# A change to a kernel

A Trainium2 kernel in raw Bass. Each change is traced through the code before it is run; then its result is given, and at the end why.

## The inputs

From the reference program:

~~~python
kernel_name = 'mk_adj_resnorm_d4_adj_r2_1a0648'
~~~

The reference program's inputs, by name, type and shape:

~~~text
x: float32 [3327, 64]
adj: float32 [3327, 3327]
L0_gnn_weights: float32 [4, 64, 64]
L0_gnn_bias: float32 [64]
L1_gnn_t: float32 [1]
L1_gnn_B: float32 [64, 64]
L1_gnn_W1: float32 [65, 128]
L1_gnn_b1: float32 [128]
L1_gnn_W2: float32 [128, 64]
L1_gnn_b2: float32 [64]
L2_gnn_weight: float32 [64, 64]
L2_gnn_bias: float32 [64]
L3_gnn_weight: float32 [64, 64]
L3_gnn_bias: float32 [64]
~~~

## The kernel

This version passes the check below. Parts that the changes do not touch are left out, as marked.

~~~python
import struct
from contextlib import ExitStack
import concourse.bass as bass
from concourse import mybir
F32 = mybir.dt.float32
BF16 = mybir.dt.bfloat16
U16 = mybir.dt.uint16
I32 = mybir.dt.int32
ALU = mybir.AluOpType
ACT = mybir.ActivationFunctionType
AX_X = mybir.AxisListType.X
P = 128
N = 3327
D = 64
NB = (N + P - 1) // P
# ... lines 16 to 22 stand in the diff
CUT = 100
UNIT = 128
DIAG = 128
MASK_BIAS = float(UNIT * CUT - UNIT * DIAG)
UNSCALE = 2.0 ** 27
NEAR = 0.5
# ... lines 29 to 33 left out
MIN_NORM = 1e-15
# ... lines 35 to 42 left out
NCONST = _at
SLOT = NB * P
STEP6 = 4
SLOTS6 = 8
FULL6 = NB // STEP6
REST6 = NB - FULL6 * STEP6
# ... lines 49 to 61 stand in the diff
def rs_gap(s):
    return RS_RING if s >= RS_RING else next(d for d in range(1, HB + 1) if (s - d) % HB % RS_RING == s)
def bf16_parts(v):
    parts = []
    for _ in range(3):
        u = struct.unpack("<I", struct.pack("<f", v))[0]
        u = (u + 0x7FFF + ((u >> 16) & 1)) & 0xFFFF0000
        parts.append(struct.unpack("<f", struct.pack("<I", u))[0])
        v -= parts[-1]
    return parts
ROOT_PARTS = bf16_parts(struct.unpack("<f", struct.pack("<f", ROOT))[0])
def gnn_kernel(nc, a_blocks, xt, wcat, consts, tri, out):
    with ExitStack() as ctx:
        def sb(name, shape, dt=F32):
            return ctx.enter_context(nc.sbuf_tensor(name, shape, dt))
        def sem(name):
            return ctx.enter_context(nc.semaphore(name))
        slots = sb("slots", [P, HB * SLOT])
        REGION = NB * D
        work = sb("work", [P, 5 * REGION])
        cst = sb("cst", [P, NCONST])
        tri_sb = sb("tri_sb", [P, 3, P], BF16)
        stats = sb("stats", [P, NB, 6])
        small = sb("small", [P, 8, NB])
# ... lines 86 to 88 left out
        banks = ctx.enter_context(nc.psum_tensor("banks", [P, 8, 512], F32))
# ... lines 90 to 94 left out
        a_slot = slots[:, :].rearrange("p (s j i) -> p s j i", s=HB, j=NB)
        a_flat = slots[:, :].rearrange("p (s w) -> p s w", s=HB)
        xt_sb = slots[0:D + 1, (HB - 1) * SLOT:HB * SLOT]
        def words(a, n):
            return work[:, a:a + n]
        def region(n):
            return words((n + 1) * REGION, REGION)
# ... lines 102 to 104 left out
            return halves(n)[:, h, s0 * D:(s0 + cnt) * D]
        def blocks(n):
            return region(n).rearrange("p (b c) -> p b c", c=D)
        doubled = words(0, REGION).rearrange("p (j c) -> p j c", c=D)
        wcat_sb = work[0:D + 1, 0:4 * D]
# ... lines 110 to 118 stand in the diff
        ht = words(1024, 512)
# ... lines 120 to 126 stand in the diff
            return words(spl_at[first] + (j - first) * SPL_W, cnt * SPL_W).bitcast(BF16).rearrange("p (j c) -> p j c", c=3 * D)
        at = (HB - ten) * SPL_W
        ci_buf = [words(at + 256 * n, 256).bitcast(BF16) for n in range(RING)]
        ci_zero = words(at + 256 * RING, 256).bitcast(BF16)
        at += 256 * (RING + 1)
        wt = [words(at + 256 * n, 256).bitcast(BF16) for n in range(RING)]
        assert at + 256 * RING <= spl_at[HB]
        oh, ol = words(2 * REGION, 512), words(2 * REGION + 512, 512)
        nf = words(0, NB * (D + 1)).rearrange("p (b c) -> p b c", c=D + 1)
        at = NB * (D + 1)
        v3 = words(at, REGION).rearrange("p (b c) -> p b c", c=D)
        at += REGION
        ot = words(at, 512)
        agg = words(at + 512, 4 * D).rearrange("p (b c) -> p b c", c=D)
# ... lines 141 to 157 stand in the diff
        gen = [slots[:, t8 + 512 * n:t8 + 512 * (n + 1)] for n in range(12)]
        gen_s = gen[11]
        ut, vt, vt2 = (slots[0:NF, t8 + (2 + n) * SLOT:t8 + (3 + n) * SLOT] for n in range(3))
        gu = words(NB * (D + 1), NB * NF).rearrange("p (b c) -> p b c", c=NF)
        ld = [sem(f"slot_loaded{s}") for s in range(HB)]
# ... lines 163 to 178 left out
        ve = sem("variance_ready")
        rt = sem("root_ready")
        zx_r, t4, c4, h4, a4, y4 = (sem(f"comm_{n}") for n in ("features", "turned", "turned_in_sbuf", "hidden", "tanh", "read"))
# ... lines 182 to 186 left out
        c5, o5, y5 = (sem(f"decay_{n}") for n in ("sum_in_sbuf", "out", "out_read"))
        pm_t = sem("deviation_ready")
        pm_r = sem("deviation_turned")
        fl_b = sem("flag_spread")
        fl_i = sem("flag_ready")
# ... lines 192 to 197 stand in the diff
        sd_rdy = sem("s_ready_vector")
        sp_rdy = sem("s_ready_pool")
        s_used = sem("s_used")
        gl = sem("gather_chain")
        gc = sem("general_chain")
        ga = sem("general_act_done")
        gv = sem("general_act_input")
        e6, b6, z6, t6, c6, o6, y6 = (sem(f"ball_{n}") for n in (
            "sum_in_sbuf", "sum_turned", "agg_ready", "agg_turned", "turned_in_sbuf", "out", "out_read"))
        a_used = sem("pass5_chunk_used")
        th = sem("act_result_ready")
        vr = sem("act_input_ready")
        fin = sem("final_chain")
        stored = sem("stored")
        block = ctx.enter_context(nc.Block())
        @block.sync
        def _(sp):
            sp.dma_start(xt_sb, xt).then_inc(x_ld, 16)
            sp.dma_start(wcat_sb, wcat).then_inc(x_ld, 16)
            sp.dma_start(cst[:, :], consts).then_inc(c_ld, 16)
            sp.dma_start(tri_sb[:, :, :], tri).then_inc(c_ld, 16)
            for s in range(HB):
                if s == HB - 1:
                    sp.wait_ge(u_ps, NB)
                sp.dma_start(a_flat[:, s], a_blocks[HB + s]).then_inc(ld[s], 16)
            for c, (s0, cnt) in enumerate(CHUNKS):
                for s in range(s0, s0 + cnt):
                    sp.wait_ge(prod, c + 1)
                    sp.wait_ge(rs_sum, s + 1)
                    sp.dma_start(a_flat[:, s], a_blocks[s]).then_inc(ld[s], 16)
            with sp.Fori(2, 5) as g:
                for c, (s0, cnt) in enumerate(CHUNKS):
                    for s in range(s0, s0 + cnt):
                        sp.wait_ge(prod, g * (2 * NC) + (c + 1 - 2 * NC))
                        sp.wait_ge(rs_sum, HB + s + 1)
                        sp.dma_start(a_flat[:, s], a_blocks[((g + 1) % 2) * HB + s]).then_inc(ld[s], 16)
            for c, (s0, cnt) in enumerate(CHUNKS):
                for s in range(s0, s0 + cnt):
                    sp.wait_ge(ci, 2 * NB * (c + 1))
                    sp.dma_start(a_flat[:, s], a_blocks[s]).then_inc(ld[s], 16)
            wide = slots[:, 0:SLOTS6 * SLOT].rearrange("p (t w) -> p t w", t=2)
            with sp.Fori(2, FULL6) as t:
                sp.wait_ge(a_used, t - 1)
                src = a_blocks[0:FULL6 * STEP6].rearrange("(t b) p w -> t p b w", b=STEP6)
                sp.dma_start(wide[:, t % 2].rearrange("p (b w) -> p b w", b=STEP6), src[t]).then_inc(ld6, 16)
                sp.wait_ge(ld6, 16 * t - 16)
                sp.sem_inc(arrived, 1)
            sp.wait_ge(a_used, FULL6 - 1)
            sp.dma_start(a_flat[:, 0:REST6, :] if FULL6 % 2 == 0 else a_flat[:, STEP6:STEP6 + REST6, :],
# ... lines 247 to 257 stand in the diff
            return ap[:, 0:cnt * P].rearrange("p (b i) -> p b i", i=P)
        def over_chunks(eng, body):
            body(0, 0, STEP6, True, STEP6)
            with eng.Fori(0, FULL6 // 2 - 1) as pair:
                body(pair * 2 + 1, 1, STEP6, False, STEP6)
                body(pair * 2 + 2, 0, STEP6, False, STEP6)
            body(FULL6 - 1, 1, STEP6, False, REST6)
            body(FULL6, 0, REST6, False, 0)
        def form_bank(par, jb):
            return 4 + (par * NB + jb) % RING
        @block.gpsimd
        def _(pool):
            with pool.Fori(0, 6) as g:
                for s in range(HB):
                    pool.wait_ge(ld[s], 16 * g + 16)
                    pool.sem_inc(arrived, 1)
            pool.wait_ge(fl_i, 1)
            fast = pool.value_load(flag_i[0:1, 0:1], min_val=0, max_val=1)
            def weighted(t, par, cnt, first, nxt):
                for jb in range(NB):
# ... lines 278 to 280 left out
                    pool.wait_ge(t_rdy, t * NB + (RING + jb + 1))
# ... lines 282 to 288 left out
        def _(pe):
            pe.wait_ge(x_ld, 32)
            pe.wait_ge(c_ld, 32)
            for b in range(NB):
                if b >= RING:
                    pe.wait_ge(u_sb, b - RING + 2)
# ... lines 295 to 298 left out
            def product(n, c, k_arrived, operand, order, ready, between):
# ... lines 300 to 302 left out
                for h in range(PAIRS):
                    if h in between:
                        between[h]()
                    for side in range(2):
                        at = 2 * h + side
                        if at in ready:
                            pe.wait_ge(*ready[at])
                        last = pe.matmul(banks[side * D:(side + 1) * D, c % 2, 0:cnt * P], operand[:, order[at], :],
                                         a_slot[:, s0:s0 + cnt, order[at], :], start=(h == 0), stop=(h == PAIRS - 1))
                last.then_inc(prod, 1)
            def back(n, c):
                pe.wait_ge(y_rdy, n + 3)
                pe.wait_ge(freed, n + 1)
                for i in range(CHUNKS[c][1]):
                    last = pe.matmul(banks[:, 2 + c % 2, i * D:(i + 1) * D], yt[c % 2][:, i * P:(i + 1) * P],
                                     const("fold"), start=True, stop=True)
                last.then_inc(bk, 1)
# ... lines 320 to 348 left out
            def turn4(m, c):
                pe.wait_ge(zx_r, m + 1)
                pe.wait_ge(c4, m + 1)
                for i in range(CHUNKS[c][1]):
                    last = pe.transpose(banks[:, 4, i * P:(i + 1) * P], zx[:, i, :], ident)
                last.then_inc(t4, 1)
# ... lines 355 to 360 left out
            def sum4(m, c):
# ... lines 362 to 364 left out
                for i in range(CHUNKS[c][1]):
# ... lines 366 to 368 left out
                    last = pe.matmul(o, ht[:, i * P:(i + 1) * P], const("w2"), start=False, stop=True)
                last.then_inc(bk, 1)
# ... lines 371 to 380 left out
            def counts(n, c, i):
# ... lines 382 to 389 left out
                pe.matmul(o, tri_sb[:, 1, :], later[:, 0:w], start=False, stop=True).then_inc(c_done, 1)
            def neighbours(n, c, i):
                w = CHUNKS[c][1] * P
                k4 = n * NB + i
                pe.wait_ge(w_rdy, k4 + (RING + 2))
# ... lines 395 to 402 left out
                for t in range(2):
                    j = NB - 1 - (i + t)
                    pe.matmul(banks[t * D:(t + 1) * D, b + 1, 0:w], split_of(j)[:, 0, 2 * D:3 * D],
                              wt[(c * NB + i + t) % RING][:, 0:w], start=(i == 0), stop=(i == NB - 2)).then_inc(w_used, 1)
            def out5(n, c):
                pe.wait_ge(c5, n + 3)
                for i in range(CHUNKS[c][1]):
                    o = banks[:, 2 * (c % 2), i * D:(i + 1) * D]
                    pe.matmul(o, oh[:, i * P:(i + 1) * P], const("lw2"), start=True, stop=False)
                    last = pe.matmul(o, ol[:, i * P:(i + 1) * P], const("lw2"), start=False, stop=True)
                last.then_inc(o5, 1)
# ... lines 414 to 444 left out
            def back6(t, cnt):
                pe.wait_ge(e6, t + 3)
                for i in range(cnt):
                    at = i * (D + 1)
                    pe.matmul(banks[:, 2, at:at + D], ot[:, i * P:(i + 1) * P], const("fold"), start=True, stop=True)
                    last = pe.matmul(banks[:, 2, at + D:at + D + 1], ex[:, i * P:(i + 1) * P], const("sel"),
                                     start=True, stop=True)
                last.then_inc(b6, 1)
            def turn6(t, cnt):
                pe.wait_ge(z6, t + 1)
                for i in range(cnt // 2):
                    last = pe.transpose(banks[:, 2, i * P:(i + 1) * P], agg_flat[:, i * P:(i + 1) * P], ident)
                last.then_inc(t6, 1)
            def out6(t, cnt):
                pe.wait_ge(c6, t + 1)
                for i in range(cnt // 2):
                    last = pe.matmul(banks[:, 2, i * P:(i + 1) * P], aggt[:, i * P:(i + 1) * P], const("lw3"),
                                     start=True, stop=True)
                last.then_inc(o6, 1)
# ... lines 464 to 473 left out
            def near(t, par, cnt, first, nxt):
                for jb in range(NB):
# ... lines 476 to 479 left out
                    if not first:
                        if jb == 5:
                            back6(t - 1, STEP6)
                        if jb == 12:
                            turn6(t - 1, STEP6)
                        if jb == 16:
                            out6(t - 1, STEP6)
                    if jb == 0:
                        pe.wait_ge(e6, t + 1)
                    done = sum(ON_POOL[:jb + 1])
                    if ON_POOL[jb]:
                        pe.wait_ge(sp_rdy, t * sum(ON_POOL) + done)
                    else:
                        pe.wait_ge(sd_rdy, t * (NB - sum(ON_POOL)) + (jb + 1 - done))
                    aggregate(par, cnt, jb, st[jb % S_RING])
                    if jb % 4 == 3 or jb == NB - 1:
                        if jb == 3:
                            pe.wait_ge(e6, t + 2)
                        for b in range(jb // 4 * 4, jb + 1):
# ... lines 499 to 514 stand in the diff
            with pe.Else():
                turned = 0
                for rnd in range(3):
                    pe.wait_ge(nat, rnd + 1)
                    for b0 in range(0, NB, 4):
                        pe.wait_ge(ft_c, turned + 1)
                        for b in range(b0, min(b0 + 4, NB)):
                            last = pe.transpose(banks[0:NF, 4 + turned % RING, (b - b0) * P:(b - b0 + 1) * P],
                                                gu[:, b, :], ident)
                        last.then_inc(ft_t, 1)
                        turned += 1
                pe.wait_ge(ft_c, RING + turned)
                def general(t, par, cnt, first, nxt):
                    for jb in range(NB):
                        pe.wait_ge(t_rdy, t * NB + (jb + RING))
                        for b, v in ((4, vt), (5, vt2)):
                            ins = pe.matmul(banks[:, b, 0:cnt * P], ut[:, jb * P:(jb + 1) * P], chunk_of(v, t, cnt * P),
                                            start=True, stop=True)
                        ins.then_inc(g_done, 1)
# ... lines 534 to 540 left out
                        pe.wait_ge(t_rdy, t * NB + (jb + RING + 1))
# ... lines 542 to 550 left out
        def _(act):
            for b in range(0, NB, 2):
                act.wait_ge(u_ps, b + 1)
                act.wait_ge(u_sb, b + 1)
                act.copy(u_all[:, :, b, :], banks[:, b % RING, 0:4 * D].rearrange("p (u c) -> p u c", u=4)).then_inc(u_sb, 1)
            def to_sbuf(n, c):
# ... lines 557 to 559 left out
                act.copy(yt[c % 2][:, 0:w], banks[:, c % 2, 0:w]).then_inc(y_rdy, 1)
            def root(nb):
                act.activation(small[:, 3, 0:nb], small[:, 2, 0:nb], ACT.Sqrt).then_inc(rt, 1)
# ... lines 563 to 566 left out
            with act.Fori(0, 2) as k:
                for c in range(NC):
                    to_sbuf(k * NC + (4 * NC + c), c)
                    act.wait_ge(ve, k * NC + (c + 1))
                    root(CHUNKS[c][1])
            def turned4(m, c):
# ... lines 573 to 575 left out
                act.copy(zxt[:, 0:w], banks[:, 4, 0:w]).then_inc(c4, 1)
            def tanh4(m, c):
                w = CHUNKS[c][1] * P
                act.wait_ge(h4, m + 1)
                act.activation(ht[:, 0:w], banks[:, 5, 0:w], ACT.Tanh, bias=hbias).then_inc(a4, 1)
            with act.Fori(0, 2) as k:
                for c in range(NC):
# ... lines 583 to 585 left out
                    act.wait_ge(ve, k * NC + (2 * NC + c + 1))
# ... lines 587 to 595 left out
            def sums5(n, c):
                w = CHUNKS[c][1] * P
                act.wait_ge(w_used, n * NB + (RING + NB))
                act.wait_ge(o5, n + 1)
                act.mul(oh[:, 0:w], banks[:, 2 * (c % 2), 0:w], UNSCALE)
                act.mul(ol[:, 0:w], banks[:, 2 * (c % 2) + 1, 0:w], UNSCALE).then_inc(c5, 1)
            with act.Fori(0, 2) as k:
                for c in range(NC):
                    for i in range(NB):
# ... lines 605 to 611 left out
                        if c == ROOT_AT[0] and i == ROOT_AT[1]:
                            with act.If(k != 0):
                                act.wait_ge(ve, 4 * NC + 1)
                                root(HB)
            sums5(2 * NC - 1, NC - 1)
            act.wait_ge(ve, 4 * NC + 2)
            root(HB)
            act.wait_ge(fl_i, 1)
            fast = act.value_load(flag_i[0:1, 0:1], min_val=0, max_val=1)
            def sums6(t, par, cnt):
                act.wait_ge(s_used, t * NB + (S_RING + NB))
                act.wait_ge(b6, t + 1)
                act.copy(ot[:, 0:cnt * P], banks[:, par, 0:cnt * P])
                act.copy(ex[:, 0:cnt * P], banks[:, 3, 0:cnt * P]).then_inc(e6, 1)
# ... lines 626 to 632 stand in the diff
                    act.wait_ge(t_rdy, t * NB + (jb + RING - 1))
                    act.activation(sq[jb % 2][:, 0:w], banks[:, form_bank(par, jb), 0:w], ACT.Square,
                                   bias=cols[:, 10:11]).then_inc(q_done, 1)
                    if not first and jb == AHEAD6:
# ... lines 637 to 653 stand in the diff
                for dst in (ut, vt, vt2):
                    for b0 in range(0, NB, 4):
                        w = min(4, NB - b0) * P
                        act.wait_ge(ft_t, turned + 1)
                        act.copy(dst[:, b0 * P:b0 * P + w], banks[0:NF, 4 + turned % RING, 0:w]).then_inc(ft_c, 1)
                        turned += 1
                def general(t, par, cnt, first, nxt):
                    with act.Fori(0, NB) as jb:
# ... lines 662 to 664 left out
                        act.activation(gen[3][:, 0:w], gen[2][:, 0:w], ACT.Sqrt).then_inc(ga, 1)
# ... lines 666 to 668 left out
                        if not first:
                            with act.If(jb == 0):
                                sums6(t - 1, 1 - par, STEP6)
                            with act.Else():
                                act.wait_ge(fl_i, 1)
                            with act.If(jb == 13):
                                turned6(t - 1, STEP6)
# ... lines 676 to 689 stand in the diff
            def chain(ins):
                linked[0] += 1
                ins.then_inc(link, 1)
                dve.wait_ge(link, linked[0])
            for s, n in ((u_sb, 1), (y_rdy, 2), (bk, 2), (freed, 2), (c4, 1), (a4, 1), (y4, 2), (c_done, 3), (w_rdy, RING),
                         (w_used, RING), (c5, 2), (o5, 1), (y5, 2), (ft_c, RING), (t_rdy, RING), (s_used, S_RING),
                         (e6, 2), (b6, 1), (rs_ps, RS_RING)):
                dve.sem_inc(s, n)
# ... lines 698 to 700 left out
            chain(dve.tensor_scalar(hbias, const("w1t"), const("tcol"), const("b1"), ALU.mult, ALU.add))
            for b in range(1, NB, 2):
                dve.wait_ge(u_ps, b + 1)
                dve.wait_ge(u_sb, b + 1)
                dve.tensor_copy(u_all[:, :, b, :], banks[:, b % RING, 0:4 * D].rearrange("p (u c) -> p u c", u=4)).then_inc(u_sb, 1)
            dve.wait_ge(u_sb, NB + 1)
            dve.tensor_tensor(region(XW1), region(XW1), region(XW3), ALU.subtract)
            dve.tensor_scalar(words(0, REGION), region(XW3), 2.0, None, ALU.mult).then_inc(doubled_r, 1)
# ... lines 709 to 712 left out
            def pass0(n, k, c):
                dve.wait_ge(bk, n + 3)
                o = rows(XW2, (k + 1) % 2, *CHUNKS[c])
                dve.scalar_tensor_tensor(o, natural(c), 2.0, o, ALU.mult, ALU.add).then_inc(freed, 1)
# ... lines 717 to 728 left out
            with dve.Fori(0, 2) as k:
                for c in range(NC):
                    dve.wait_ge(bk, k * NC + (2 * NC + c + 3))
                    o = rows(XW1, k, *CHUNKS[c])
                    dve.tensor_tensor(o, natural(c), o, ALU.add).then_inc(freed, 1)
            dve.wait_ge(rs_ps, NB + RS_RING)
            chain(dve.tensor_scalar(neg_rs[:, :], banks[:, 4, 0:NB], -1.0, None, ALU.mult))
            def norm(*args):
                for _ in norm_parts(*args):
                    pass
            def norm_parts(y, x, base, nb, roots):
                n = [0]
                def step(ins):
                    n[0] += 1
                    ins.then_inc(ln_c, 1)
                    dve.wait_ge(ln_c, base + n[0])
                def col(i):
                    return stats[:, 0:nb, i]
                mean, dif, var, std, rec = (small[:, i, 0:nb] for i in (0, 1, 2, 3, 4))
                dve.tensor_tensor(mean, col(1), col(4), ALU.add)
                dve.tensor_tensor(dif, col(1), col(4), ALU.subtract)
                step(dve.tensor_tensor(var, col(2), col(5), ALU.add))
                step(dve.tensor_scalar(mean, mean, 0.5, None, ALU.mult))
                step(dve.tensor_tensor(dif, dif, dif, ALU.mult))
                step(dve.scalar_tensor_tensor(var, dif, D / 4.0, var, ALU.mult, ALU.add))
                step(dve.tensor_scalar(var, var, 0.25 / D, EPS / 4, ALU.mult, ALU.add))
                dve.sem_inc(ve, 1)
                yield
                step(dve.tensor_tensor(x, y, mean.unsqueeze(2).to_broadcast([P, nb, D]), ALU.subtract))
                yield
                dve.wait_ge(rt, roots + 1)
                step(dve.reciprocal(rec, std))
                step(dve.tensor_tensor(rec, rec, var, ALU.mult))
                step(dve.tensor_tensor(std, std, rec, ALU.add))
                step(dve.reciprocal(rec, std))
                yield
                step(dve.tensor_tensor(x, x, rec.unsqueeze(2).to_broadcast([P, nb, D]), ALU.mult))
                assert n[0] == LN_STEPS
            def stats_of(ap, s0, cnt):
                for s in range(s0, s0 + cnt):
                    last = dve.bn_stats(stats[:, s, :], ap[:, (s - s0) * D:(s - s0 + 1) * D])
                return last
            def by_block(ap):
                return ap.rearrange("p (s c) -> p s c", c=D)
            with dve.Fori(0, 2) as k:
                h = (k + 1) % 2
                for c, (s0, cnt) in enumerate(CHUNKS):
                    dve.wait_ge(bk, k * NC + (4 * NC + c + 3))
                    y = rows(XW0, h, s0, cnt)
                    dve.tensor_tensor(y, natural(c), y, ALU.add).then_inc(freed, 1)
                    dve.wait_ge(freed, k * NC + (4 * NC + c + 3))
                    dve.tensor_copy(cols[:, 8:9], hbias)
                    stats_of(y, 0, cnt).then_inc(link, 1)
                    dve.wait_ge(link, k * NC + (linked[0] + c + 1))
                    norm(by_block(y), by_block(rows(X1, h, s0, cnt)), k * (NC * LN_STEPS) + c * LN_STEPS, cnt, k * NC + c)
                    dve.sem_inc(x1_rdy, 1)
            linked[0] += 2 * NC
            def features4(m):
                k, c = divmod(m, NC)
                s0, cnt = CHUNKS[c]
                dve.wait_ge(c4, m + 1)
                x = by_block(rows(X1, k, s0, cnt))
                rs = neg_rs[:, k * HB + s0:k * HB + s0 + cnt]
# ... lines 792 to 797 stand in the diff
                s0, cnt = CHUNKS[c]
                x2 = rows(X2, k, s0, cnt)
                dve.wait_ge(bk, m + (6 * NC + 3))
                dve.tensor_tensor(by_block(x2), by_block(banks[:, 6 + c % 2, 0:cnt * D]),
                                  const("b2").unsqueeze(1).to_broadcast([P, cnt, D]), ALU.add).then_inc(y4, 1)
                dve.wait_ge(y4, m + 3)
                chain(stats_of(x2, 0, cnt))
                norm(by_block(x2), by_block(x2), (2 * NC + m) * LN_STEPS, cnt, 2 * NC + m)
                if m + 1 < 2 * NC:
                    features4(m + 1)
                x2, parts4 = by_block(x2), split_of(k * HB + s0, cnt)
                chain(dve.tensor_copy(parts4[:, :, 0:D], x2))
                chain(dve.tensor_tensor(x2, x2, parts4[:, :, 0:D], ALU.subtract))
                chain(dve.tensor_copy(parts4[:, :, D:2 * D], x2))
                dve.tensor_tensor(parts4[:, :, 2 * D:3 * D], x2, parts4[:, :, D:2 * D], ALU.subtract).then_inc(spl_rdy, 1)
# ... lines 813 to 819 stand in the diff
                s0, cnt = CHUNKS[c]
                dve.wait_ge(c_done, k4 + 1)
                if i == 0:
                    dve.wait_ge(arrived, k * HB + (4 * HB + s0 + cnt))
                later = ci_buf[(g - 1) % RING] if i else ci_zero
                for part, (b, e) in enumerate(((0, 2), (2, cnt))):
                    if i:
                        dve.wait_ge(ci, 2 * k4 - 1 + part)
                    dve.scalar_tensor_tensor(split(ci_buf[g % RING], cnt)[:, b:e], a_slot[:, s0 + b:s0 + e, NB - 1 - i, :],
                                             0.0, split(later, cnt)[:, b:e], ALU.not_equal, ALU.add).then_inc(ci, 1)
            def read5(n, h, c):
                s0, cnt = CHUNKS[c]
                dve.wait_ge(o5, n + 2)
                o = rows(X2, h, s0, cnt)
                dve.tensor_tensor(o, banks[:, 2 * (c % 2), 0:cnt * D], o, ALU.add).then_inc(y5, 1)
            nrm = small[:, 0, :]
# ... lines 836 to 839 left out
            def early_norm():
# ... lines 841 to 843 left out
                last = stats_of(rows(X2, 1, 6, HB - 6), 6, HB - 6)
# ... lines 845 to 852 left out
            with dve.Fori(0, 2) as k:
                early = early_norm()
# ... lines 855 to 878 left out
            dve.tensor_reduce(cols[:, 0:1], dev, AX_X, ALU.max).then_inc(pm_t, 1)
# ... lines 880 to 888 left out
            dve.sem_inc(fl_i, 1)
# ... lines 890 to 910 left out
            def gather6(t, cnt):
                n = [0]
                def step(ins):
                    n[0] += 1
                    ins.then_inc(gl, 1)
                    dve.wait_ge(gl, t * GATHER + n[0])
                x = by_block(some(t, cnt, region(X2), D))
# ... lines 918 to 920 left out
                step(dve.tensor_tensor(tmp, o[:, :, 0:D], x, ALU.mult))
                step(dve.tensor_reduce(e, tmp, AX_X, ALU.add))
                step(dve.scalar_tensor_tensor(e, e, -2.0, o[:, :, D], ALU.mult, ALU.add))
                step(dve.tensor_tensor(e, e, some(t, cnt, g1, 1), ALU.mult))
                step(dve.tensor_tensor(tmp, x, e.unsqueeze(2).to_broadcast([P, cnt, D]), ALU.mult))
                step(dve.tensor_tensor(agg[:, 0:cnt, :], o[:, :, 0:D],
                                       some(t, cnt, bg1, 1).unsqueeze(2).to_broadcast([P, cnt, D]), ALU.mult))
                step(dve.tensor_tensor(agg[:, 0:cnt, :], agg[:, 0:cnt, :], tmp, ALU.subtract))
                dve.sem_inc(z6, 1)
                assert n[0] == GATHER
            def read6(t, cnt):
# ... lines 932 to 938 stand in the diff
                    dve.wait_ge(t_rdy, t * NB + (RING + jb + 1))
                    dve.tensor_tensor(s, s, a6(par, jb, cnt), ALU.mult).then_inc(sd_rdy, 1)
                for jb in range(NB):
                    w = cnt * P
                    dve.wait_ge(q_done, t * NB + (jb + 1))
                    dve.wait_ge(s_used, t * NB + (jb + 1))
                    dve.scalar_tensor_tensor(st[jb % S_RING][:, 0:w], sq[jb % 2][:, 0:w], FAR,
                                             banks[:, form_bank(par, jb), 0:w], ALU.add, ALU.mult).then_inc(t_rdy, 1)
# ... lines 947 to 950 left out
                    if not first:
                        if jb == 3:
                            dve.wait_ge(sd_rdy, t * (NB - sum(ON_POOL)))
                            dve.wait_ge(sp_rdy, t * sum(ON_POOL))
                            dve.sem_inc(a_used, 1)
                        if jb == 12:
# ... lines 957 to 998 stand in the diff
                NT = (NB + 3) // 4
                chain(dve.memset(gu[:, :, D + 1:D + 3], 1.0))
                chain(dve.tensor_copy(gu[:, :, 0:D], x3))
                dve.tensor_copy(gu[:, :, D], nrm).then_inc(nat, 1)
                dve.wait_ge(ft_c, RING + NT)
                chain(dve.memset(gu[:, :, D + 2:D + 3], 0.0))
                chain(dve.memset(gu[:, :, D:D + 1], 1.0))
                dve.tensor_scalar(gu[:, :, 0:D], x3, -2.0, None, ALU.mult)
                dve.tensor_copy(gu[:, :, D + 1], nrm).then_inc(nat, 1)
                dve.wait_ge(ft_c, RING + 2 * NT)
                chain(dve.memset(gu[:, :, D + 1:D + 2], 1.0))
                dve.tensor_copy(gu[:, :, D], nrm).then_inc(nat, 1)
                factors()
                KG = 26
                def general(t, par, cnt, first, nxt):
                    w = cnt * P
                    with dve.Fori(0, NB) as jb:
                        it = t * NB + jb
                        n = [0]
                        def step(ins):
                            n[0] += 1
                            ins.then_inc(gc, 1)
                            dve.wait_ge(gc, it * KG + n[0])
                        dm, rec, r, root, z, lp, lm, f, qq, mask, tmp = (g[:, 0:w] for g in gen[0:11])
# ... lines 1023 to 1028 left out
                        dve.sem_inc(gv, 1)
                        dve.wait_ge(ga, 2 * it + 1)
                        step(dve.tensor_scalar(z, root, TANH_CLIP, None, ALU.min))
                        dve.sem_inc(gv, 1)
# ... lines 1033 to 1044 left out
                        step(dve.tensor_tensor(f, f, mask, ALU.mult))
                        step(dve.tensor_tensor(f, f, lp, ALU.add))
                        step(dve.tensor_tensor(f, f, rec, ALU.mult))
                        assert n[0] == KG, n[0]
                        dve.wait_ge(arrived, t + (6 * HB - 1))
                        dve.wait_ge(s_used, it + S_RING)
                        by_j = a_slot[:, par * STEP6:par * STEP6 + cnt].rearrange("p s j i -> p j s i")
                        dve.tensor_tensor(split(gen_s, cnt), split(f, cnt), by_j[:, jb, :, :], ALU.mult)\
                            .then_inc(t_rdy, 1)
                        if not first:
                            with dve.If(jb == 8):
                                dve.sem_inc(a_used, 1)
                                gather6(t - 1, STEP6)
                            with dve.Else():
                                dve.wait_ge(fl_i, 1)
                            with dve.If(jb == 20):
                                read6(t - 1, STEP6)
# ... lines 1062 to 1096 stand in the diff
    import concourse.bacc as _bacc
    from concourse import mybir as _mybir
    from concourse.bass_utils import run_bass_kernel_spmd as _run
    g = {k: np.ascontiguousarray(v) for k, v in inputs.items()}
    f32 = np.float32
    adj = np.zeros((NP, NP), f32)
    adj[:N, :N] = g["adj"]
    a_blocks = np.ascontiguousarray(adj.reshape(NB, P, NB, P).transpose(0, 3, 2, 1)).reshape(NB, P, NB * P)
    xt = np.zeros((D + 1, NP), f32)
    xt[:D, :N] = g["x"].T
# ... lines 1107 to 1109 left out
    for i, k in enumerate((3, 2, 1, 0)):
# ... lines 1111 to 1141 left out
    args = [nc.dram_tensor(n, a.shape, _mybir.dt.from_np(a.dtype), kind="ExternalInput").ap() for n, a in arrays.items()]
    args.append(nc.dram_tensor("out", (N, D), _mybir.dt.float32, kind="ExternalOutput").ap())
# ... lines 1144 to 1146 left out
~~~

## The check

Each version is built for the chip and then run in the instruction-level simulator with its race detector on. The run must end, and the outputs must be finite and agree with the reference within bounds. A version can fail by a data race, a semaphore race, a deadlock, NaN or inf, wrong values, a read of memory that it has not written, or a refusal by the build. The simulator fills memory that was never written with NaN and refuses most reads of bytes that still belong to an earlier tile. The race detector takes semaphore waits and drains, with what follows from them, as order. Queue order serves between TensorE's matmuls and transposes, except in the row-tile case below; on another engine it does not order a compute instruction's write after an earlier compute instruction's read, whatever the distance. It also counts as data races, when nothing orders them, two engines on one PSUM bank and 32-partition quadrant, reads included; two matmuls from different row tiles of one tiling mode into one bank and quadrant; and two Pool instructions in which different Q7 cores both read or both write the same 16 partitions, the cores being counted from each operand's start partition. A wait on an engine's compute instruction covers its earlier compute instructions. Most reads of SBUF or PSUM bytes last written under another tensor's name are refused, padding included.

## Change 1, to the kernel above

~~~diff
--- before.py
+++ after.py
@@ -16,7 +16,7 @@
 NP = NB * P
 HB = NB // 2
 EPS = 1e-5
-CHUNKS = [(0, 4), (4, 3), (7, 3), (10, 3)]
+CHUNKS = [(0, 3), (3, 4), (7, 3), (10, 3)]
 NC = len(CHUNKS)
 PAIRS = NB // 2
 assert sum(c for _, c in CHUNKS) == HB and NB % 2 == 0
@@ -49,13 +49,16 @@
 ON_POOL = [jb % 2 == 0 for jb in range(NB)]
 NF = D + 3
 KA, KB = 2 * D, D + 16
+HALF_NAT = KB + D
 RING = 4
 QUARTER = P // 4
+EARLY_CHUNK = FULL6 - 1
 S_RING = HB
 AHEAD6 = 6
 LN_STEPS = 11
 ROOT_AT = (1, 21)
-FIN_ALL = 13
+FIN_STEPS = 12
+EARLY = (FULL6 - 2) * STEP6
 RS_RING = 6
 def rs_buf(s):
     return s % RS_RING
@@ -110,9 +113,8 @@
         u_all = words(REGION, 4 * REGION).rearrange("p (u b c) -> p u b c", u=4, c=D)
         XW3, XW2, XW1, XW0 = 0, 1, 2, 3
         X1, X2 = 1, 3
-        yt_w = (512, 384)
-        yt = [words(REGION + 512 * n, yt_w[n]) for n in range(2)]
-        assert all(cnt * P <= yt_w[c % 2] for c, (_, cnt) in enumerate(CHUNKS))
+        yt_w = [max(cnt for _, cnt in CHUNKS[n::2]) * P for n in range(2)]
+        yt = [words(REGION, yt_w[0]), words(REGION + yt_w[0], yt_w[1])]
         rsp = words(REGION + sum(yt_w), RS_RING * P).rearrange("p (b i) -> p b i", i=P)
         zx = words(0, 512).rearrange("p (b c) -> p b c", c=P)
         zxt = words(512, 512)
@@ -120,7 +122,7 @@
         SPL_W = 3 * D // 2
         seven, ten = CHUNKS[2][0], CHUNKS[3][0]
         spl_at = {0: 3 * REGION, HB: 2 * REGION - seven * SPL_W, HB + seven: 3 * REGION + HB * SPL_W, HB + ten: 0}
-        assert REGION + 512 + yt_w[1] + seven * SPL_W <= 2 * REGION and (HB + ten - seven) * SPL_W <= REGION
+        assert REGION + sum(yt_w) + seven * SPL_W <= 2 * REGION and (HB + ten - seven) * SPL_W <= REGION
         assert sum(yt_w) + RS_RING * P <= REGION
         def split_of(j, cnt=1):
             first = max(b for b in spl_at if b <= j)
@@ -141,17 +143,21 @@
         agg_flat = words(at + 512, 4 * D)
         tmp6 = words(at + 768, 4 * D).rearrange("p (b c) -> p b c", c=D)
         aggt = words(at + 1024, 2 * P)
-        parts = words(at + 1280, 128).bitcast(BF16)[:, 0:NB * 9].rearrange("p (b c) -> p b c", c=9)
-        ex = words(at + 1408, 512)
-        assert at + 1920 <= (X2 + 1) * REGION
+        parts = words(at + 1280, NB * 6).bitcast(BF16).rearrange("p (b c) -> p b c", c=12)
+        ex = words(at + 1440, 512)
+        assert 1280 + NB * 6 <= 1440 and at + 1952 <= (X2 + 1) * REGION
         x3 = blocks(X2)
+        SQUARES_AT = at + 1952
+        assert SQUARES_AT + EARLY * D <= (X2 + 1) * REGION
         t8 = SLOTS6 * SLOT
         ua, ub, va, vb = (slots[0:k, t8 + n * SLOT // 2:t8 + (n + 1) * SLOT // 2].bitcast(BF16)
                           for n, k in enumerate((KA, KB, KA, KB)))
-        nat_w = (KA + KB) // 2 * NB
-        nu, nv = (slots[:, t8 + 2 * SLOT + n * nat_w:t8 + 2 * SLOT + (n + 1) * nat_w].bitcast(BF16)
-                  .rearrange("p (b c) -> p b c", c=KA + KB) for n in range(2))
-        assert 2 * nat_w <= 2 * SLOT
+        nat_w = NB * HALF_NAT
+        natural_f = slots[:, t8 + 2 * SLOT:t8 + 2 * SLOT + nat_w].bitcast(BF16).rearrange("p (b u c) -> p b u c", u=2, c=HALF_NAT)
+        nu, nv = natural_f[:, :, 0, :], natural_f[:, :, 1, :]
+        tiles5 = ((va, nu, 0, KA, -2.0), (ub, nu, D, KB, 1.0), (ua, nv, 0, KA, 1.0), (vb, nv, D, KB, -2.0))
+        turns5 = [(b0, tile) for b0 in range(0, NB, 8) for tile in tiles5]
+        assert nat_w <= 2 * SLOT
         st = [slots[:, t8 + 2 * SLOT + 512 * n:t8 + 2 * SLOT + 512 * (n + 1)] for n in range(S_RING)]
         sq = [slots[:, t8 + 4 * SLOT + 512 * n:t8 + 4 * SLOT + 512 * (n + 1)] for n in range(2)]
         assert 512 * S_RING <= 2 * SLOT
@@ -192,6 +198,7 @@
         nat = sem("features_ready")
         ft_t = sem("features_turned")
         ft_c = sem("features_copied")
+        ft_v = sem("features_copied_vector")
         g_done = sem("forms_done")
         q_done = sem("squares_done")
         t_rdy = sem("weights_before_a")
@@ -247,11 +254,13 @@
                          a_blocks[FULL6 * STEP6:NB].rearrange("b p w -> p b w")).then_inc(ld6, 16)
             sp.wait_ge(ld6, 16 * (FULL6 - 1))
             sp.sem_inc(arrived, 1)
-            sp.wait_ge(fin, FIN_ALL)
-            full = N // P
-            sp.dma_start(out[0:full * P].rearrange("(b p) c -> p b c", p=P), v3[:, 0:full, :]).then_inc(stored, 16)
-            sp.dma_start(out[full * P:N], v3[0:N - full * P, full, :]).then_inc(stored, 16)
-            sp.wait_ge(stored, 32)
+            by_rows = out[0:(NB - 1) * P].rearrange("(b p) c -> p b c", p=P)
+            sp.wait_ge(fin, FIN_STEPS)
+            sp.dma_start(by_rows[:, 0:EARLY, :], v3[:, 0:EARLY, :]).then_inc(stored, 16)
+            sp.wait_ge(fin, 2 * FIN_STEPS)
+            sp.dma_start(by_rows[:, EARLY:, :], v3[:, EARLY:NB - 1, :]).then_inc(stored, 16)
+            sp.dma_start(out[(NB - 1) * P:N], v3[0:N - (NB - 1) * P, NB - 1, :]).then_inc(stored, 16)
+            sp.wait_ge(stored, 48)
         def a6(par, jb, cnt):
             return a_slot[:, par * STEP6:par * STEP6 + cnt, jb, :]
         def split(ap, cnt):
@@ -499,16 +508,15 @@
                             last_column(cnt, b, st[b % S_RING])
             with pe.If(fast != 0):
                 pe.wait_ge(nat, 1)
-                turned = 0
-                for src, off, k in ((nu, 0, KA), (nu, KA, KB), (nv, 0, KA), (nv, KA, KB)):
-                    for b0 in range(0, NB, 8):
-                        pe.wait_ge(ft_c, turned + 1)
-                        for b in range(b0, min(b0 + 8, NB)):
-                            last = pe.transpose(banks[0:k, 4 + turned % RING, :].bitcast(BF16)[:, (b - b0) * P:(b - b0 + 1) * P],
-                                                src[:, b, off:off + k], tri_sb[:, 2, :])
-                        last.then_inc(ft_t, 1)
-                        turned += 1
-                pe.wait_ge(ft_c, RING + turned)
+                for n, (b0, (_, src, off, k, _)) in enumerate(turns5):
+                    if n >= 4:
+                        pe.wait_ge(*((ft_c, RING + n // 2 - 1) if n % 2 == 0 else (ft_v, n // 2 - 1)))
+                    for b in range(b0, min(b0 + 8, NB)):
+                        last = pe.transpose(banks[0:k, n % 4, :].bitcast(BF16)[:, (b - b0) * P:(b - b0 + 1) * P],
+                                            src[:, b, off:off + k], tri_sb[:, 2, :])
+                    last.then_inc(ft_t, 1)
+                pe.wait_ge(ft_c, RING + len(turns5) // 2)
+                pe.wait_ge(ft_v, len(turns5) // 2)
                 for jb in range(AHEAD6):
                     forms(0, 0, STEP6, jb)
                 over_chunks(pe, near)
@@ -626,7 +634,17 @@
             def turned6(t, cnt):
                 act.wait_ge(t6, t + 1)
                 act.copy(aggt[:, 0:cnt // 2 * P], banks[:, 2, 0:cnt // 2 * P]).then_inc(c6, 1)
+            def final_acts(nth, nb):
+                act.wait_ge(vr, 2 * nth + 1)
+                act.activation(small[:, 1, 0:nb], small[:, 0, 0:nb], ACT.Sqrt).then_inc(th, 1)
+                yield
+                act.wait_ge(vr, 2 * nth + 2)
+                act.activation(small[:, 5, 0:nb], small[:, 4, 0:nb], ACT.Tanh).then_inc(th, 1)
+                yield
+                act.wait_ge(ve, 4 * NC + (3 + nth))
+                root(nb)
             def squares(t, par, cnt, first, nxt):
+                early = final_acts(0, EARLY)
                 for jb in range(NB):
                     w = cnt * P
                     act.wait_ge(g_done, t * NB + (jb + 1))
@@ -637,17 +655,14 @@
                         sums6(t - 1, 1 - par, STEP6)
                     if not first and jb == 19:
                         turned6(t - 1, STEP6)
+                    if t is EARLY_CHUNK and jb in (7, 9, 20):
+                        next(early, None)
             with act.If(fast != 0):
-                turned = 0
-                for dst, k in ((ua, KA), (ub, KB), (va, KA), (vb, KB)):
-                    for b0 in range(0, NB, 8):
-                        if turned % 2 == 0:
-                            w = min(8, NB - b0) * P
-                            act.wait_ge(ft_t, turned + 1)
-                            act.wait_ge(ft_c, turned + RING)
-                            act.copy(dst[:, b0 * P:b0 * P + w], banks[0:k, 4 + turned % RING, :].bitcast(BF16)[:, 0:w])\
-                                .then_inc(ft_c, 1)
-                        turned += 1
+                for n, (b0, (dst, _, _, k, factor)) in enumerate(turns5):
+                    if n % 2 == 0:
+                        w = min(8, NB - b0) * P
+                        act.wait_ge(ft_t, n + 1)
+                        act.mul(dst[:, b0 * P:b0 * P + w], banks[0:k, n % 4, :].bitcast(BF16)[:, 0:w], factor).then_inc(ft_c, 1)
                 over_chunks(act, squares)
             with act.Else():
                 turned = 0
@@ -676,14 +691,12 @@
                             with act.Else():
                                 act.wait_ge(fl_i, 1)
                 over_chunks(act, general)
+                for _ in final_acts(0, EARLY):
+                    pass
             sums6(FULL6, FULL6 % 2, REST6)
             turned6(FULL6, REST6)
-            act.wait_ge(vr, 1)
-            act.activation(small[:, 1, :], small[:, 0, :], ACT.Sqrt).then_inc(th, 1)
-            act.wait_ge(vr, 2)
-            act.activation(small[:, 5, :], small[:, 4, :], ACT.Tanh).then_inc(th, 1)
-            act.wait_ge(ve, 4 * NC + 3)
-            root(NB)
+            for _ in final_acts(1, NB - EARLY):
+                pass
         @block.vector
         def _(dve):
             linked = [0]
@@ -792,6 +805,7 @@
                 dve.tensor_copy(zx[:, 0:cnt, D:2 * D], x)
                 dve.tensor_tensor(zx[:, 0:cnt, 0:D], x, rs.unsqueeze(2).to_broadcast([P, cnt, D]), ALU.mult)\
                     .then_inc(zx_r, 1)
+            chain(dve.memset(ci_zero, 0.0))
             features4(0)
             for m in range(2 * NC):
                 k, c = divmod(m, NC)
@@ -813,7 +827,6 @@
                 dve.wait_ge(spl_rdy, m + 1)
                 chain(dve.tensor_tensor(x2, x2, parts4[:, :, 0:D], ALU.add))
                 chain(dve.tensor_tensor(x2, x2, const("lb2").unsqueeze(1).to_broadcast([P, cnt, D]), ALU.add))
-            chain(dve.memset(ci_zero, 0.0))
             def masks(k, n, c, i):
                 k4 = n * NB + i
                 g = c * NB + i
@@ -932,7 +945,43 @@
                 dve.wait_ge(o6, t + 1)
                 dve.tensor_tensor(by_block(some(t, cnt, words(NB * (D + 1), REGION), D)), by_block(banks[:, 2, 0:cnt * D]),
                                   const("lb3").unsqueeze(1).to_broadcast([P, cnt, D]), ALU.add).then_inc(y6, 1)
+            def final_parts(b0, nb, nth, transformed):
+                n = [nth * FIN_STEPS]
+                def step(ins):
+                    n[0] += 1
+                    ins.then_inc(fin, 1)
+                    dve.wait_ge(fin, n[0])
+                ss, root, rec, vn, tanh = (small[:, i, 0:nb] for i in (0, 1, 2, 4, 5))
+                v, x = v3[:, b0:b0 + nb, :], x3[:, b0:b0 + nb, :]
+                v_flat = words(NB * (D + 1) + b0 * D, nb * D)
+                dve.wait_ge(y6, transformed)
+                sqo = by_block(words(SQUARES_AT, nb * D))
+                step(dve.tensor_tensor(sqo, v, v, ALU.mult))
+                yield
+                step(dve.tensor_reduce(ss, sqo, AX_X, ALU.add))
+                dve.sem_inc(vr, 1)
+                yield
+                dve.wait_ge(th, 2 * nth + 1)
+                step(dve.tensor_scalar(root, root, MIN_NORM, None, ALU.max))
+                step(dve.reciprocal(rec, root))
+                step(dve.tensor_tensor(rec, rec, ss, ALU.mult))
+                step(dve.tensor_tensor(vn, rec, root, ALU.add))
+                step(dve.tensor_scalar(vn, vn, 0.5, MIN_NORM, ALU.mult, ALU.max))
+                dve.sem_inc(vr, 1)
+                yield
+                step(dve.reciprocal(rec, vn))
+                dve.wait_ge(th, 2 * nth + 2)
+                step(dve.tensor_tensor(rec, rec, tanh, ALU.mult))
+                step(dve.tensor_tensor(v, v, rec.unsqueeze(2).to_broadcast([P, nb, D]), ALU.mult))
+                yield
+                step(dve.tensor_tensor(v, v, x, ALU.add))
+                yield
+                step(stats_of(v_flat, 0, nb))
+                yield
+                yield from norm_parts(v, v, (4 * NC + 2 + nth) * LN_STEPS, nb, 4 * NC + 2 + nth)
+                dve.sem_inc(fin, FIN_STEPS * (nth + 1) - n[0])
             def near(t, par, cnt, first, nxt):
+                early = final_parts(0, EARLY, 0, FULL6 - 2)
                 def times_a(jb):
                     s = split(st[jb % S_RING], cnt)
                     dve.wait_ge(arrived, t + (6 * HB - 1))
@@ -957,42 +1006,40 @@
                             gather6(t - 1, STEP6)
                         if jb == 23:
                             read6(t - 1, STEP6)
+                    if t is EARLY_CHUNK and jb in (4, 6, 8, 10, 14, 16, 18, 20, 22, 24):
+                        next(early, None)
+                if t is EARLY_CHUNK:
+                    assert next(early, None) is None
             with dve.If(fast != 0):
                 saved = linked[0]
                 xb = nf[:, :, 0:D]
                 chain(dve.tensor_copy(nu[:, :, 0:D], xb))
+                dve.tensor_copy(nv[:, :, 0:D], nu[:, :, 0:D])
                 dve.tensor_copy(nu[:, :, D:2 * D], nu[:, :, 0:D])
-                chain(dve.tensor_tensor(nu[:, :, KA:KA + D], xb, nu[:, :, 0:D], ALU.subtract))
-                dve.tensor_scalar(nv[:, :, 0:D], nu[:, :, 0:D], -2.0, None, ALU.mult)
-                dve.tensor_scalar(nv[:, :, D:2 * D], nu[:, :, KA:KA + D], -2.0, None, ALU.mult)
-                dve.tensor_scalar(nv[:, :, KA:KA + D], nu[:, :, 0:D], -2.0, None, ALU.mult)
+                chain(dve.tensor_tensor(nv[:, :, D:2 * D], xb, nu[:, :, 0:D], ALU.subtract))
                 r = tmp6.rearrange("p b c -> p (b c)")[:, 0:NB]
                 for at_, src in ((0, nb_), (3, beta)):
                     chain(dve.tensor_copy(parts[:, :, at_], src))
                     chain(dve.tensor_tensor(r, src, parts[:, :, at_], ALU.subtract))
                     chain(dve.tensor_copy(parts[:, :, at_ + 1], r))
                     chain(dve.tensor_tensor(parts[:, :, at_ + 2], r, parts[:, :, at_ + 1], ALU.subtract))
-                chain(dve.tensor_copy(parts[:, :, 6:9], parts[:, :, 0:3]))
-                ex = KA + D
+                dve.tensor_scalar(parts[:, :, 6:9], parts[:, :, 3:6], -0.5, None, ALU.mult)
+                chain(dve.tensor_scalar(parts[:, :, 9:12], parts[:, :, 0:3], -0.5, None, ALU.mult))
                 for i, (a, b) in enumerate(((0, 0), (0, 1), (1, 0), (1, 1), (0, 2), (2, 0))):
-                    dve.tensor_copy(nu[:, :, ex + i:ex + i + 7:6], parts[:, :, a:a + 4:3])
-                    dve.tensor_copy(nv[:, :, ex + i:ex + i + 7:6], parts[:, :, 3 + b:3 + b + 4:3])
-                dve.memset(nu[:, :, ex + 12:ex + 15], 1.0)
-                dve.memset(nu[:, :, ex + 15:ex + 16], 0.0)
+                    dve.tensor_copy(nu[:, :, KA + i:KA + i + 7:6], parts[:, :, a:a + 4:3])
+                    dve.tensor_copy(nv[:, :, KA + i:KA + i + 7:6], parts[:, :, 6 + b:6 + b + 4:3])
+                dve.memset(nu[:, :, KA + 12:KA + 15], 1.0)
+                dve.memset(nu[:, :, KA + 15:KA + 16], 0.0)
                 for i, part in enumerate(ROOT_PARTS):
-                    dve.memset(nv[:, :, ex + 12 + i:ex + 13 + i], -part)
-                dve.memset(nv[:, :, ex + 15:ex + 16], 0.0).then_inc(nat, 1)
+                    dve.memset(nv[:, :, KA + 12 + i:KA + 13 + i], part / 2)
+                dve.memset(nv[:, :, KA + 15:KA + 16], 0.0).then_inc(nat, 1)
+                for n, (b0, (dst, _, _, k, factor)) in enumerate(turns5):
+                    if n % 2 == 1:
+                        w = min(8, NB - b0) * P
+                        dve.wait_ge(ft_t, n + 1)
+                        dve.tensor_scalar(dst[:, b0 * P:b0 * P + w], banks[0:k, n % 4, :].bitcast(BF16)[:, 0:w],
+                                          factor, None, ALU.mult).then_inc(ft_v, 1)
                 factors()
-                turned = 0
-                for dst, k in ((ua, KA), (ub, KB), (va, KA), (vb, KB)):
-                    for b0 in range(0, NB, 8):
-                        if turned % 2 == 1:
-                            w = min(8, NB - b0) * P
-                            dve.wait_ge(ft_t, turned + 1)
-                            dve.wait_ge(ft_c, turned + RING)
-                            dve.tensor_copy(dst[:, b0 * P:b0 * P + w], banks[0:k, 4 + turned % RING, :].bitcast(BF16)[:, 0:w])\
-                                .then_inc(ft_c, 1)
-                        turned += 1
                 over_chunks(dve, near)
                 linked[0], saved = saved, linked[0]
             with dve.Else():
@@ -1062,35 +1109,12 @@
                             with dve.Else():
                                 dve.wait_ge(fl_i, 1)
                 over_chunks(dve, general)
+                for _ in final_parts(0, EARLY, 0, FULL6 - 2):
+                    pass
             gather6(FULL6, REST6)
             read6(FULL6, REST6)
-            nf_ = [0]
-            def fstep(ins):
-                nf_[0] += 1
-                ins.then_inc(fin, 1)
-                dve.wait_ge(fin, nf_[0])
-            dve.wait_ge(y6, FULL6 + 1)
-            sqo = nf[:, :, 0:D]
-            ss, root, rec, vn, tanh = (small[:, i, :] for i in (0, 1, 2, 4, 5))
-            fstep(dve.tensor_tensor(sqo, v3, v3, ALU.mult))
-            fstep(dve.tensor_reduce(ss, sqo, AX_X, ALU.add))
-            dve.sem_inc(vr, 1)
-            dve.wait_ge(th, 1)
-            fstep(dve.tensor_scalar(root, root, MIN_NORM, None, ALU.max))
-            fstep(dve.reciprocal(rec, root))
-            fstep(dve.tensor_tensor(rec, rec, ss, ALU.mult))
-            fstep(dve.tensor_tensor(vn, rec, root, ALU.add))
-            fstep(dve.tensor_scalar(vn, vn, 0.5, MIN_NORM, ALU.mult, ALU.max))
-            dve.sem_inc(vr, 1)
-            fstep(dve.reciprocal(rec, vn))
-            dve.wait_ge(th, 2)
-            fstep(dve.tensor_tensor(rec, rec, tanh, ALU.mult))
-            fstep(dve.tensor_tensor(v3, v3, rec.unsqueeze(2).to_broadcast([P, NB, D]), ALU.mult))
-            fstep(dve.tensor_tensor(v3, v3, x3, ALU.add))
-            fstep(stats_of(words(NB * (D + 1), REGION), 0, NB))
-            norm(v3, v3, (4 * NC + 2) * LN_STEPS, NB, 4 * NC + 2)
-            dve.sem_inc(fin, 1)
-            assert nf_[0] + 1 == FIN_ALL
+            for _ in final_parts(EARLY, NB - EARLY, 1, FULL6 + 1):
+                pass
 def kernel(**inputs):
     import numpy as np
     import ml_dtypes
~~~

### Trace

1. Hunks in order.
 - CHUNKS becomes (0,3),(3,4),(7,3),(10,3).
 - HALF_NAT=144, EARLY_CHUNK, FIN_STEPS=12 and EARLY are added; FIN_ALL=13 is removed.
 - yt widths are computed from CHUNKS.
 - parts grows to 12 columns, ex moves, SQUARES_AT is added, nu/nv are interleaved in natural_f, tiles5/turns5 are added.
 - Semaphore ft_v is added.
 - The store is split in two stages on fin.
 - PE transposes move to banks 0 to 3 with ft_c/ft_v.
 - ACT gets final_acts at t=5, a scaled copy, and a tail.
 - The ci_zero memset moves earlier.
 - DVE gets final_parts, hooks in near, new feature writes, and copies before factors().
 - The old tail is removed.

2. Numbers: NB=26, HB=13, REGION=1664, SLOT=3328, FULL6=6, REST6=2, EARLY_CHUNK=5, EARLY=16. over_chunks passes Python integer 5 in `body(FULL6 - 1, 1, ...)`, while the loop trips pass expressions over pair covering t=1..4. So `t is EARLY_CHUNK` selects only that body.

3. yt: `CHUNKS[0::2]` has 3 and 3, giving 384; `CHUNKS[1::2]` has 4 and 3, giving 512. The sum is 896 as before, and every chunk c fits yt[c%2]. rsp keeps its base, and 896+768=1664 ≤ REGION closes the assertion. Chunk starts 7 and 10 keep the split addresses.

4. Does the earlier ci_zero memset land on live bytes? at=(13-10)*96=288; ci_zero is 288+1024=1312 to 1568. zx is 0 to 512, zxt 512 to 1024, ht 1024 to 1536. So ci_zero overlaps ht at 1312 to 1536, since `ht = words(1024, 512)`. Then tanh4 for a four-block chunk writes w=512 words and fills 1024 to 1536 with tanh values, after ci_zero was cleared.
 But does the base address hold? In `at = (HB - ten) * SPL_W`, `ten = CHUNKS[3][0]`=10, so at=288 stands. CHUNKS has a chunk of 4 (c=1), and `act.activation(ht[:, 0:w], ...)` with w=512 runs for m=1 and m=5, after the memset. With the memset gone from its old place after the m loop, nothing printed clears ci_zero again.

5. Consequence of step 4: `later = ci_buf[(g - 1) % RING] if i else ci_zero` with i=0 adds words 1312 and up, as bf16, to the non-zero mask. Elements of ci_zero for cnt=3 are 384 bf16 = 192 words, 1312 to 1504, all inside ht; for cnt=4, 256 words to 1568. These bytes hold fp32 tanh halves from m=5 (or 384-word rewrites: w=384 reaches 1408 only). So the running count starts from garbage rather than zero, and the neighbour weights and pass 5 output become wrong, perhaps NaN since low halves of fp32 are arbitrary bf16 patterns.

6. Is the write of ht ordered with the memset? The memset is `chain`ed before `features4(0)`; ht is written by ACT after h4, following PE work on zxt, itself after t4, zx_r. zx_r comes from features4, behind the memset on DVE. So the memset is ordered before every ht write: no race on that pair. The masks read at i=0 on DVE follows `bk` waits, from PE sum4, which read ht after ACT wrote it. So that read is ordered too; the damage is a value fault.

7. Transposes: turns5 has 4*4=16 entries. n=4 waits ft_c ≥ 4+1, the ACT copy of n=0, same bank 0; n=5 waits ft_v ≥ 1, the DVE copy of n=1; n=15 waits ft_v ≥ 6, covering n=11. Final waits are 12 and 8. ACT reads banks 0 and 2, DVE 1 and 3, so reader and writer of one bank alternate by semaphore. Earlier readers of banks 0 to 3 lie behind `nat`.

8. Algebra: va=-2[hi,hi], ua=[hi,lo], ub=[hi,extras], vb=-2[lo,extras]. The sum is -2(hi·hi+lo·hi+hi·lo) plus extras; parts 6 to 11 carry -0.5, and part/2 times -2 gives -part. Columns 128 to 143 are all written. nat_w=3744 ≤ 6656. It agrees with the old form.

9. factors() now follows the odd copies. aggregate waits sp_rdy or sd_rdy, behind DVE's t_rdy, which follows factors(). Which rows g1, bg1 and cols 10 occupy, and who writes them, is in left-out lines.

10. Hooks: DVE at jb 4 to 24 makes ten calls; final_parts yields six times, norm_parts three more, and the tenth call ends it. ACT jb 7 waits vr 1 from DVE jb 6; DVE jb 8 waits th 1; ACT 9 waits vr 2; DVE 10 waits th 2; ACT 20 waits ve from DVE 18; DVE 22 waits rt. Each wait points to an earlier trip, so no cycle. Squares at 5306 to 6330 lie under 6656 and past ex, which ends at 5306.

11. fin: count the steps. mult 1, reduce 2, max 3, reciprocal 4, mult 5, add 6, clamp 7, reciprocal 8, tanh mult 9, scale 10, add x 11, stats_of 12. n ends at nth*12+12, so `dve.sem_inc(fin, FIN_STEPS * (nth + 1) - n[0])` adds 0. The old tail had 12 steps plus one increment against FIN_ALL=13.

12. Consequence: `sp.wait_ge(fin, FIN_STEPS)` is met when stats_of completes. norm_parts then still writes v: `step(dve.tensor_tensor(x, y, mean..., ALU.subtract))` and the final multiply, both with x=v. The DMA of `v3[:, 0:EARLY, :]` reads those bytes with nothing ordering it against either write; those steps increment ln_c, on which SP never waits. The second store at fin ≥ 24 has the same defect. SP's ld6 waits do not wait for those writes either, so the race is real.

13. Weighing. Step 4's corrupted ci_zero would give wrong values or NaN, but only if the words coincide at that time, and hbias-era layout is partly unprinted. Step 12 is certain by semaphores: fin reaches 12 before normalisation, and the race detector sees an unordered DMA read and DVE writes. A zero increment might be refused by the builder, which is not known from the code. The race detector reports during the run, ahead of any comparison of outputs. The forecast is a data race on v3 between the output store and the last layer norm.

Verdict before the run: it fails with a data race (chance of passing: 3 in 100).

### Result

The version produced NaN or inf.

~~~text
NonfiniteError: work has 58 nan elements, 0.177001953125%
~~~

## Trying a fix

Steps 4 and 5 found it. The 58 NaN are 0.177% of 32768 elements: 128 partitions by the two 128-column blocks of `ci_zero` that `masks` reads first from `work`. The clear must follow the last `ht` write. Steps 11 and 12 also hold: `fin` needs a thirteenth count.

~~~diff
--- before.py
+++ after.py
@@ -58,5 +58,5 @@
 LN_STEPS = 11
 ROOT_AT = (1, 21)
-FIN_STEPS = 12
+FIN_STEPS = 13
 EARLY = (FULL6 - 2) * STEP6
 RS_RING = 6
@@ -806,5 +806,4 @@
                 dve.tensor_tensor(zx[:, 0:cnt, 0:D], x, rs.unsqueeze(2).to_broadcast([P, cnt, D]), ALU.mult)\
                     .then_inc(zx_r, 1)
-            chain(dve.memset(ci_zero, 0.0))
             features4(0)
             for m in range(2 * NC):
@@ -828,4 +827,5 @@
                 chain(dve.tensor_tensor(x2, x2, parts4[:, :, 0:D], ALU.add))
                 chain(dve.tensor_tensor(x2, x2, const("lb2").unsqueeze(1).to_broadcast([P, cnt, D]), ALU.add))
+            chain(dve.memset(ci_zero, 0.0))
             def masks(k, n, c, i):
                 k4 = n * NB + i
~~~

The last `bk` wait puts the memset behind every use of `ht`, so the masks start from zero. With 13, `fin` gains its last count only after each normalisation, and the second round starts at 13 and ends at 26, matching both SP waits. The remaining risk is in left-out lines: which rows of `small` the early tail shares with `gather6`, and what `factors()` writes now that it runs later. Chance of passing: 77 in 100.

The patched version passed the check.

The run confirms the two repairs together; neither was run alone, and the patched version was not run on a chip. The patch cures both faults and gives up the earlier clear, one part of the change. The try states the operand as fact, but the message names only `work`; that it is `ci_zero`, or the output made from it, is likely, from the element count. The `fin` race never showed in a run, so the code alone supports it.

## Why change 1 failed

The deciding rule is that a clear holds only until the next write of its bytes; the overlapping word ranges come from the code. Before the change the memset stood after the m loop, where DVE had waited on `bk` for the last `sum4`, which reads `ht`. A chip would be harmed too, since the same bytes are overwritten (not run).

For the store, engines are ordered only through semaphores, as the Trainium skill's architecture page states. The old `FIN_ALL` counted one increment after `norm`.

The trace in hindsight. Steps 4 and 5 reached the cause, even "perhaps NaN". Step 13 ranked it wrongly: "only if the words coincide at that time, and hbias-era layout is partly unprinted". Yet step 4 had computed both ranges from printed lines and step 6 had shown the order, so the coincidence was certain. Step 13 also let the detector report "ahead of any comparison of outputs", without asking which instruction runs first: `masks` runs in the decay pass, long before any `fin` wait, and NaN or inf is itself a failure in the check; the message names `work`, an on-chip buffer, not the output.

Steps 11 and 12 stand on the code, but the first run stopped before that race.

To carry over. When a clear of a hand-placed buffer is moved earlier, work out its word range and every overlay written between the new place and the first read. With two certain faults, rank them by which instruction executes first, and read arbitrary fp32 halves taken as bf16 as a NaN source.
